# A change to a kernel

A Trainium2 kernel in Tile for eight cores. Each change is traced through the code before it is run; then its result is given, and at the end why.

## The inputs

From the reference program:

~~~python
kernel_name = 'mk_prb_d1_jaxref_r4_728603'
~~~

The reference program's inputs, by name, type and shape, before any split over the cores:

~~~text
L0_attn_x: bfloat16 [16, 1024, 256]
L0_attn_log_A: bfloat16 [256, 32]
L0_attn_B_w: bfloat16 [32, 256]
L0_attn_B_b: bfloat16 [32]
L0_attn_C_w: bfloat16 [32, 256]
L0_attn_C_b: bfloat16 [32]
L0_attn_D_skip: bfloat16 [256]
L0_attn_dt_w: bfloat16 [256, 256]
L0_attn_dt_b: bfloat16 [256]
L0_ffn_wg: bfloat16 [256, 8]
L0_ffn_w1: bfloat16 [8, 256, 1024]
L0_ffn_b1: bfloat16 [8, 1024]
L0_ffn_w2: bfloat16 [8, 1024, 256]
L0_ffn_b2: bfloat16 [8, 256]
~~~

## The kernel

This version passes the check below. Lines that stand in the diff are not repeated here, as marked.

~~~python
import numpy as np
import concourse.bass as bass
import concourse.tile as tile
from concourse import mybir
from concourse.kernels.custom_comms.mesh import tile_mesh_allgather_device
BF = mybir.dt.bfloat16
F32 = mybir.dt.float32
I32 = mybir.dt.int32
U32 = mybir.dt.uint32
ACTF = mybir.ActivationFunctionType
OP = mybir.AluOpType
AX = mybir.AxisListType
NCORE = 8
S = 1024
D = 256
NST = 32
E = 8
H = 1024
NT = 16
CAP = 4096
NSLOT_T = 39
NG = 4
GN = NST // NG
def input_shard_spec():
    return {"L0_attn_x": (("core_a", "core_b", "hbm"), None, None)}
def kernel(tc: tile.TileContext, ins: dict, outs: list) -> None:
    nc = tc.nc
    x = ins["L0_attn_x"]
    out = outs[0]
    groups = [list(range(NCORE))]
    eye = np.eye(128, dtype=np.float32)
    ident_d = nc.inline_tensor(eye, name="c_ident")
    upper_d = nc.inline_tensor(np.triu(np.ones((128, 128), np.float32), 1), name="c_upper")
    sel_d = nc.inline_tensor(
        np.kron(np.eye(8, dtype=np.float32), np.ones((1, 128), np.float32)), name="c_sel"
    )
    iota8_d = nc.inline_tensor(np.arange(8, dtype=np.float32)[None, :], name="c_iota8")
    iotaj_d = nc.inline_tensor(
        np.repeat(np.arange(40, dtype=np.float32), 8)[None, :], name="c_iotaj"
    )
    before_d = nc.inline_tensor(np.tril(np.ones((8, 8), np.float32), -1), name="c_before")
    from contextlib import ExitStack
    with ExitStack() as stk:
# ... lines 44 to 52 stand in the diff
        psY = stk.enter_context(tc.psum_pool(name="psY", bufs=1))
        psM = stk.enter_context(tc.psum_pool(name="psM", bufs=2))
        def mtile(shape, dt=F32):
            return psM.tile(shape, dt, name="m", tag="m")
        nc.scalar.preload_act_table_set("natural_log_exp_and_others")
        x_sb = big.tile([128, NT, D], BF, name="x_sb")
        for s in range(2):
            for q in range(2):
                eng = nc.sync if q == 0 else nc.scalar
                lo = s * 8 + q * 4
                eng.dma_start(
                    out=x_sb[:, lo : lo + 4, :],
                    in_=x[s, q * 512 : (q + 1) * 512, :].rearrange("(i p) d -> p i d", p=128),
                )
        ident = cst.tile([128, 128], BF, name="ident")
# ... lines 68 to 75 stand in the diff
        nc.sync.dma_start(out=iotaj[:], in_=iotaj_d[0:1, :].rearrange("o (j e) -> o j e", e=8))
        pid = nc.sync.partition_id()
        before = cst.tile([128, 8], F32, name="before")
        nc.sync.dma_start(
            out=before[:],
            in_=before_d[bass.ds(pid, 1), :].partition_broadcast(128).rearrange("p o e -> p (o e)"),
        )
        ones = cst.tile([128, 128], BF, name="ones")
        nc.vector.memset(ones[:], 1.0)
        dtw = tmp.tile([128, 2, D], BF, name="dtw", bufs=1)
        nc.scalar.dma_start(out=dtw[:], in_=ins["L0_attn_dt_w"][:, :].rearrange("(k p) d -> p k d", p=128))
        bcw = tmp.tile([64, D], BF, name="bcw", bufs=1)
        nc.scalar.dma_start(out=bcw[0:32, :], in_=ins["L0_attn_B_w"][:, :])
        nc.scalar.dma_start(out=bcw[32:64, :], in_=ins["L0_attn_C_w"][:, :])
        wg = cst.tile([128, 2, E], BF, name="wg")
        nc.sync.dma_start(out=wg[:], in_=ins["L0_ffn_wg"][:, :].rearrange("(k p) e -> p k e", p=128))
        dtb = cst.tile([128, 2], BF, name="dtb")
        nc.sync.dma_start(out=dtb[:], in_=ins["L0_attn_dt_b"][:].rearrange("(k p) -> p k", p=128))
        dsk = cst.tile([128, 2], BF, name="dsk")
        nc.sync.dma_start(out=dsk[:], in_=ins["L0_attn_D_skip"][:].rearrange("(k p) -> p k", p=128))
        cb = cst.tile([32, 1], BF, name="cb")
        nc.sync.dma_start(out=cb[:], in_=ins["L0_attn_C_b"][:].rearrange("(p o) -> p o", o=1))
        bb = cst.tile([128, NST], BF, name="bb")
        nc.sync.dma_start(
            out=bb[:],
            in_=ins["L0_attn_B_b"][:].rearrange("(o n) -> o n", o=1).partition_broadcast(128).rearrange("p o n -> p (o n)"),
        )
        logA = tmp.tile([128, 2, NST], BF, name="logA", bufs=1)
        nc.sync.dma_start(out=logA[:], in_=ins["L0_attn_log_A"][:, :].rearrange("(k p) n -> p k n", p=128))
        negA = cst.tile([128, 2, NST], F32, name="negA")
        nc.scalar.activation(negA[:], logA[:], ACTF.Exp)
        nc.vector.tensor_scalar(negA[:], negA[:], -1.0, None, OP.mult)
        dtb_f = cst.tile([128, 2], F32, name="dtb_f")
        nc.vector.tensor_copy(dtb_f[:], dtb[:])
        cb_f = cst.tile([32, 1], F32, name="cb_f")
        nc.vector.tensor_copy(cb_f[:], cb[:])
        eps = cst.tile([128, 1], F32, name="eps")
        nc.vector.memset(eps[:], 1e-5)
        wT = cst.tile([128, 2, D], BF, name="wT")
        bcT = cst.tile([128, 2, 64], BF, name="bcT")
        pt = mtile([128, 2, D], BF)
        for k in range(2):
            for m in range(2):
                nc.tensor.transpose(pt[:, k, m * 128 : (m + 1) * 128], dtw[:, m, k * 128 : (k + 1) * 128], ident[:])
        nc.scalar.copy(wT[:], pt[:])
        pt = mtile([128, 2, 64], BF)
        for k in range(2):
            nc.tensor.transpose(pt[:, k, :], bcw[:, k * 128 : (k + 1) * 128], ident[0:64, 0:64])
        nc.scalar.copy(bcT[:], pt[:])
        diagD = cst.tile([128, 2, 128], BF, name="diagD")
        dsk_f = cst.tile([128, 2], F32, name="dsk_f")
        nc.vector.tensor_copy(dsk_f[:], dsk[:])
        for k in range(2):
            nc.vector.tensor_scalar(diagD[:, k, :], ident[:], dsk_f[:, k : k + 1], None, OP.mult)
        mv = cst.tile([128, NT, 2], F32, name="mv")
# ... lines 131 to 223 stand in the diff
                out=dg[:],
                in_=b_sb[:, s * 8 : (s + 1) * 8, n : n + 1].to_broadcast([128, 8, 128]),
                pattern=[[0, 8], [1, 128]],
                compare_op=OP.is_equal,
                fill=0.0,
# ... lines 229 to 239 stand in the diff
                    lhsT=wTok[:, s * 8 + j, hf * 128 : (hf + 1) * 128],
                    rhs=dg[:, j, :],
# ... lines 242 to 277 stand in the diff
                    nc.tensor.matmul(
                        pl[:, j, :], lhsT=xT[:, k, j * 128 : (j + 1) * 128], rhs=wg[:, k, :], start=k == 0, stop=k == 1
# ... lines 280 to 428 stand in the diff
            nc.scalar.copy(o[:], p[:])
# ... lines 430 to 493 stand in the diff
~~~

## The check

Each version is built for the chip and then run in the instruction-level simulator with its race detector on. The run must end, and the outputs must be finite and agree with the reference within bounds. A version can fail by a data race, a semaphore race, a deadlock, NaN or inf, wrong values, a read of memory that it has not written, or a refusal by the build. The simulator fills memory that was never written with NaN and refuses most reads of bytes that still belong to an earlier tile. Tile gives a tile its slot at its first write; tiles of one tag take their slots in the order in which the code first writes them, while other ready work may be reordered; a deadlock over slots is found when the kernel is built.

## Change 1, to the kernel above

~~~diff
--- before.py
+++ after.py
@@ -44,9 +44,9 @@
         cst = stk.enter_context(tc.tile_pool(name="cst", bufs=1))
         big = stk.enter_context(tc.tile_pool(name="big", bufs=1))
         tmp = stk.enter_context(tc.tile_pool(name="tmp", bufs=2))
-        rep = stk.enter_context(tc.tile_pool(name="rep", bufs=GN + 4))
+        rep = stk.enter_context(tc.tile_pool(name="rep", bufs=GN + 2))
         lop = stk.enter_context(tc.tile_pool(name="lop", bufs=3))
-        ysp = stk.enter_context(tc.tile_pool(name="ysp", bufs=2 * NG + 2))
+        ysp = stk.enter_context(tc.tile_pool(name="ysp", bufs=2 * NG + 1))
         ffp = stk.enter_context(tc.tile_pool(name="ffp", bufs=2))
         dr = stk.enter_context(tc.tile_pool(name="dr", bufs=1, space=bass.MemoryType.DRAM))
         psU = stk.enter_context(tc.psum_pool(name="psU", bufs=2))
@@ -68,8 +68,9 @@
         nc.gpsimd.dma_start(out=ident[:], in_=ident_d[:, :])
         upper = cst.tile([128, 128], BF, name="upper")
         nc.gpsimd.dma_start(out=upper[:], in_=upper_d[:, :])
-        sel = cst.tile([8, 1024], BF, name="sel")
-        nc.gpsimd.dma_start(out=sel[:], in_=sel_d[:, :])
+        sel = cst.tile([128, 1024], BF, name="sel")
+        nc.vector.memset(sel[:], 0.0)
+        nc.gpsimd.dma_start(out=sel[0:8, :], in_=sel_d[:, :])
         iota8 = cst.tile([128, 8], F32, name="iota8")
         nc.sync.dma_start(out=iota8[:], in_=iota8_d[0:1, :].partition_broadcast(128).rearrange("p o e -> p (o e)"))
         iotaj = cst.tile([1, 40, 8], F32, name="iotaj")
@@ -131,93 +132,97 @@
         rstd = cst.tile([128, NT], F32, name="rstd")
         xn = big.tile([128, NT, D], BF, name="xn")
         xnT = big.tile([128, 2, NT * 128], BF, name="xnT")
-        def layer_norm(s):
-            for i in range(s * 8, s * 8 + 8):
+        def stats(lo, hi):
+            for i in range(lo, hi):
                 st = tmp.tile([128, nc.vector.BN_STATS_DIM], F32, name="bnst", bufs=4)
                 nc.vector.bn_stats(st[:], x_sb[:, i, :])
                 nc.vector.bn_aggr(mv[:, i, :], st[:])
-            sl = slice(s * 8, s * 8 + 8)
             lv = tmp.tile([128, 8], F32, name="lv")
-            nc.scalar.activation(lv[:], mv[:, sl, 1], ACTF.Ln, bias=eps[:])
-            nc.scalar.activation(rstd[:, sl], lv[:], ACTF.Exp, scale=-0.5)
-            for i in range(s * 8, s * 8 + 8):
+            nc.scalar.activation(lv[:, 0 : hi - lo], mv[:, lo:hi, 1], ACTF.Ln, bias=eps[:])
+            nc.scalar.activation(rstd[:, lo:hi], lv[:, 0 : hi - lo], ACTF.Exp, scale=-0.5)
+        def normalise(lo, hi):
+            for i in range(lo, hi):
                 nc.vector.tensor_scalar(
                     xn[:, i, :], x_sb[:, i, :], mv[:, i, 0:1], rstd[:, i : i + 1], OP.subtract, OP.mult
                 )
-            for k in range(2):
-                p = mtile([128, 1024], BF)
-                for j in range(8):
+        def flip(dst, src, lo):
+            p = mtile([128, 2, 512], BF)
+            for k in range(2):
+                for j in range(4):
                     nc.tensor.transpose(
-                        p[:, j * 128 : (j + 1) * 128], xn[:, s * 8 + j, k * 128 : (k + 1) * 128], ident[:]
+                        p[:, k, j * 128 : (j + 1) * 128], src[:, lo + j, k * 128 : (k + 1) * 128], ident[:]
                     )
-                nc.scalar.copy(xnT[:, k, s * 1024 : (s + 1) * 1024], p[:])
+            nc.scalar.copy(dst[:, :, lo * 128 : (lo + 4) * 128], p[:])
         dt = big.tile([128, 2, NT * 128], F32, name="dt")
         wTok = big.tile([128, NT, D], BF, name="wTok")
         b_sb = big.tile([128, NT, NST], BF, name="b_sb")
-        c_dram = dr.tile([2, NST, S], BF, name="c_dram")
-        def project(s):
-            cols = slice(s * 1024, (s + 1) * 1024)
-            for hf in range(2):
-                z = psU.tile([128, 1024], F32, name="z", tag="u")
-                for nb in range(2):
-                    for k in range(2):
-                        nc.tensor.matmul(
-                            z[:, nb * 512 : (nb + 1) * 512],
-                            lhsT=wT[:, k, hf * 128 : (hf + 1) * 128],
-                            rhs=xnT[:, k, s * 1024 + nb * 512 : s * 1024 + (nb + 1) * 512],
-                            start=k == 0,
-                            stop=k == 1,
-                        )
-                a = lop.tile([128, 1024], F32, name="sp_a", tag="abar")
-                nc.scalar.activation(a[:], z[:], ACTF.Abs, bias=dtb_f[:, hf : hf + 1])
-                nc.scalar.activation(a[:], a[:], ACTF.Exp, scale=-1.0)
-                nc.scalar.activation(a[:], a[:], ACTF.Ln, bias=1.0)
-                r = lop.tile([128, 1024], F32, name="sp_r", tag="abar")
+        c_dram = [dr.tile([NST, S], BF, name="c_dram%d" % s) for s in range(2)]
+        def proj_bc(s):
+            pb = mtile([128, 8, NST])
+            for j in range(8):
+                for k in range(2):
+                    nc.tensor.matmul(
+                        pb[:, j, :],
+                        lhsT=xnT[:, k, s * 1024 + j * 128 : s * 1024 + (j + 1) * 128],
+                        rhs=bcT[:, k, 0:32],
+                        start=k == 0,
+                        stop=k == 1,
+                    )
+            nc.vector.tensor_tensor(
+                b_sb[:, s * 8 : (s + 1) * 8, :], pb[:],
+                bb[:].unsqueeze(1).to_broadcast([128, 8, NST]), OP.add,
+            )
+            c_sb = tmp.tile([32, 1024], BF, name="c_sb", bufs=1)
+            for nb in range(2):
+                pc = mtile([32, 512])
+                for k in range(2):
+                    nc.tensor.matmul(
+                        pc[:],
+                        lhsT=bcT[:, k, 32:64],
+                        rhs=xnT[:, k, s * 1024 + nb * 512 : s * 1024 + (nb + 1) * 512],
+                        start=k == 0,
+                        stop=k == 1,
+                    )
+                nc.vector.tensor_scalar(
+                    c_sb[:, nb * 512 : (nb + 1) * 512], pc[:], cb_f[:, 0:1], None, OP.add
+                )
+            nc.sync.dma_start(out=c_dram[s][:, :], in_=c_sb[:])
+        def proj_dt(s, hf, nb):
+            c0 = s * 1024 + nb * 512
+            cols = slice(c0, c0 + 512)
+            z = mtile([128, 512])
+            for k in range(2):
+                nc.tensor.matmul(
+                    z[:], lhsT=wT[:, k, hf * 128 : (hf + 1) * 128], rhs=xnT[:, k, cols], start=k == 0, stop=k == 1
+                )
+            a = tmp.tile([128, 512], F32, name="sp_a")
+            r = tmp.tile([128, 512], F32, name="sp_r")
+            nc.scalar.activation(a[:], z[:], ACTF.Abs, bias=dtb_f[:, hf : hf + 1])
+            if s == 0:
                 nc.vector.tensor_scalar(r[:], z[:], dtb_f[:, hf : hf + 1], 0.0, OP.add, OP.max)
-                eng = nc.vector if s == 0 else nc.gpsimd
-                eng.tensor_tensor(dt[:, hf, cols], r[:], a[:], OP.add)
-                w = lop.tile([128, 1024], BF, name="w", tag="h")
-                eng.tensor_tensor(w[:], dt[:, hf, cols], xnT[:, hf, cols], OP.mult)
-                p = mtile([128, 8, 128], BF)
-                for j in range(8):
-                    nc.tensor.transpose(p[:, j, :], w[:, j * 128 : (j + 1) * 128], ident[:])
-                nc.scalar.copy(wTok[:, s * 8 : (s + 1) * 8, hf * 128 : (hf + 1) * 128], p[:])
-                if hf == 0:
-                    pb = mtile([128, 8, NST])
-                    for j in range(8):
-                        for k in range(2):
-                            nc.tensor.matmul(
-                                pb[:, j, :],
-                                lhsT=xnT[:, k, s * 1024 + j * 128 : s * 1024 + (j + 1) * 128],
-                                rhs=bcT[:, k, 0:32],
-                                start=k == 0,
-                                stop=k == 1,
-                            )
-                    nc.vector.tensor_tensor(
-                        b_sb[:, s * 8 : (s + 1) * 8, :], pb[:],
-                        bb[:].unsqueeze(1).to_broadcast([128, 8, NST]), OP.add,
-                    )
-                    c_sb = tmp.tile([32, 1024], BF, name="c_sb")
-                    for nb in range(2):
-                        pc = mtile([32, 512])
-                        for k in range(2):
-                            nc.tensor.matmul(
-                                pc[:],
-                                lhsT=bcT[:, k, 32:64],
-                                rhs=xnT[:, k, s * 1024 + nb * 512 : s * 1024 + (nb + 1) * 512],
-                                start=k == 0,
-                                stop=k == 1,
-                            )
-                        nc.vector.tensor_scalar(
-                            c_sb[:, nb * 512 : (nb + 1) * 512], pc[:], cb_f[:, 0:1], None, OP.add
-                        )
-                    nc.sync.dma_start(out=c_dram[s, :, :], in_=c_sb[:])
+            else:
+                nc.scalar.activation(r[:], z[:], ACTF.Relu, bias=dtb_f[:, hf : hf + 1])
+            nc.scalar.activation(a[:], a[:], ACTF.Exp, scale=-1.0)
+            nc.scalar.activation(a[:], a[:], ACTF.Ln, bias=1.0)
+            eng = nc.vector if s == 0 else nc.gpsimd
+            eng.tensor_tensor(dt[:, hf, cols], r[:], a[:], OP.add)
+            w = tmp.tile([128, 512], BF, name="w")
+            eng.tensor_tensor(w[:], dt[:, hf, cols], xnT[:, hf, cols], OP.mult)
+            return w
+        def proj_w(s, hf, nb, w):
+            p = mtile([128, 4, 128], BF)
+            for j in range(4):
+                nc.tensor.transpose(p[:, j, :], w[:, j * 128 : (j + 1) * 128], ident[:])
+            lo = s * 8 + nb * 4
+            nc.scalar.copy(wTok[:, lo : lo + 4, hf * 128 : (hf + 1) * 128], p[:])
         y_parts = {}
+        reps = {}
+        cost = {"P": 0.0, "D": 0.0}
         def rep_tiles(s, n):
             cr = rep.tile([128, 1024], BF, name="cr")
             nc.sync.dma_start(
                 out=cr[:],
-                in_=c_dram[s, n : n + 1, :].partition_broadcast(128).rearrange("p o t -> p (o t)"),
+                in_=c_dram[s][n : n + 1, :].partition_broadcast(128).rearrange("p o t -> p (o t)"),
             )
             dg = rep.tile([128, 8, 128], BF, name="dg")
             nc.gpsimd.affine_select(
@@ -229,11 +234,23 @@
                 base=0,
                 channel_multiplier=-1,
             )
-            return cr, dg
-        def unit(s, hf, n, cr, dg, y, first, last, on_dve):
-            ab = lop.tile([128, 1024], F32, name="ab", tag="abar")
-            nc.scalar.activation(ab[:], dt[:, hf, s * 1024 : (s + 1) * 1024], ACTF.Exp, scale=negA[:, hf, n : n + 1])
+            cost["P"] += 1.05
+            reps[s, n] = cr, dg
+        units = [
+            (s, g, hf, g * GN + q)
+            for s in range(2) for g in range(NG) for hf in range(2) for q in range(GN)
+        ]
+        NU = len(units)
+        ab, uu, hh, hcs, ys_ps = {}, {}, {}, {}, {}
+        def emit_a(i):
+            s, g, hf, n = units[i]
+            t = lop.tile([128, 1024], F32, name="ab", tag="abar", bufs=4)
+            nc.scalar.activation(t[:], dt[:, hf, s * 1024 : (s + 1) * 1024], ACTF.Exp, scale=negA[:, hf, n : n + 1])
+            ab[i] = t
+        def emit_u(i):
+            s, g, hf, n = units[i]
             u = psU.tile([128, 1024], F32, name="u", tag="u")
+            dg = reps[s, n][1]
             for j in range(8):
                 nc.tensor.matmul(
                     u[:, j * 128 : (j + 1) * 128],
@@ -242,36 +259,54 @@
                     start=True,
                     stop=True,
                 )
-            h = lop.tile([128, 1024], BF, name="h", tag="h")
-            nc.vector.tensor_tensor_scan(h[:], ab[:], u[:], 0.0, OP.mult, OP.add)
-            hc = lop.tile([128, 1024], BF, name="hc", tag="hc")
-            (nc.vector if on_dve else nc.gpsimd).tensor_tensor(hc[:], h[:], cr[:], OP.mult)
+            uu[i] = u
+        def emit_s(i):
+            h = lop.tile([128, 1024], BF, name="h", tag="h", bufs=4)
+            nc.vector.tensor_tensor_scan(h[:], ab.pop(i)[:], uu.pop(i)[:], 0.0, OP.mult, OP.add)
+            hh[i] = h
+            cost["D"] += 2.19
+        def emit_h(i, eng):
+            s, g, hf, n = units[i]
+            hc = lop.tile([128, 1024], BF, name="hc", tag="hc", bufs=4)
+            eng.tensor_tensor(hc[:], hh.pop(i)[:], reps[s, n][0][:], OP.mult)
+            hcs[i] = hc
+        def emit_n(i):
+            s, g, hf, n = units[i]
+            q = n - g * GN
+            if q == 0:
+                ys_ps[0] = [psY.tile([128, 512], F32, name="y%d" % nb) for nb in range(2)]
+            hc = hcs.pop(i)
             for nb in range(2):
                 nc.tensor.matmul(
-                    y[:, nb * 512 : (nb + 1) * 512], lhsT=ident[:], rhs=hc[:, nb * 512 : (nb + 1) * 512],
-                    start=first, stop=last,
-                )
+                    ys_ps[0][nb][:], lhsT=ident[:], rhs=hc[:, nb * 512 : (nb + 1) * 512],
+                    start=q == 0, stop=q == GN - 1,
+                )
+            if q == GN - 1:
+                ys = ysp.tile([128, 1024], BF, name="ys")
+                for nb in range(2):
+                    nc.scalar.copy(ys[:, nb * 512 : (nb + 1) * 512], ys_ps[0][nb][:])
+                y_parts[s, hf, g] = ys
         gate = cst.tile([128, NT, 2], F32, name="gate")
         slot = cst.tile([128, NT, 2], I32, name="slot")
         te = cst.tile([1, 40], I32, name="te")
         xd = dr.tile([40 * 128, D], BF, name="xd")
         od = dr.tile([40 * 128, D], BF, name="od")
-        def router():
+        R = {}
+        sh = [128, NT, E]
+        sh4 = [128, NT, 2, E]
+        def r_tile(name, shape, dt_=F32):
+            R[name] = tmp.tile(shape, dt_, name="r_" + name, bufs=1)
+            return R[name]
+        def router_0():
             zero = ffp.tile([128, 1024], BF, name="zero", tag="hT")
-            nc.vector.memset(zero[:], 0.0)
+            nc.gpsimd.memset(zero[:], 0.0)
             nc.sync.dma_start(
                 out=xd[:, :].rearrange("(a p b) d -> p a (b d)", p=128, b=4),
                 in_=zero[:].unsqueeze(1).to_broadcast([128, 10, 1024]),
             )
-            xT = tmp.tile([128, 2, NT * 128], BF, name="xT", bufs=1)
-            for s in range(2):
-                for k in range(2):
-                    p = mtile([128, 1024], BF)
-                    for j in range(8):
-                        nc.tensor.transpose(
-                            p[:, j * 128 : (j + 1) * 128], x_sb[:, s * 8 + j, k * 128 : (k + 1) * 128], ident[:]
-                        )
-                    nc.scalar.copy(xT[:, k, s * 1024 : (s + 1) * 1024], p[:])
+            R["xT"] = big.tile([128, 2, NT * 128], BF, name="xT", tag="xT")
+        def router_1():
+            xT = R["xT"]
             pl = mtile([128, NT + 1, E])
             for j in range(NT):
                 for k in range(2):
@@ -280,149 +315,179 @@
                     )
             for k in range(2):
                 nc.tensor.matmul(pl[:, NT, :], lhsT=ones[:], rhs=wg[:, k, :], start=k == 0, stop=k == 1)
-            cs = tmp.tile([128, E], F32, name="cs")
+            cs = r_tile("cs", [128, E])
             nc.vector.tensor_copy(cs[:], pl[:, NT, :])
-            lg = tmp.tile([128, NT, E], F32, name="lg", bufs=1)
-            t1 = tmp.tile([128, NT, E], F32, name="t1", bufs=1)
-            sh = [128, NT, E]
+            lg = r_tile("lg", sh)
+            t1 = r_tile("t1", sh)
             nc.vector.tensor_tensor(
                 t1[:], mv[:, :, 0:1].to_broadcast(sh), cs[:].unsqueeze(1).to_broadcast(sh), OP.mult
             )
             nc.vector.tensor_tensor(lg[:], pl[:, 0:NT, :], t1[:], OP.subtract)
             nc.vector.tensor_tensor(lg[:], lg[:], rstd[:].unsqueeze(2).to_broadcast(sh), OP.mult)
-            mx = tmp.tile([128, NT, 8], F32, name="mx", bufs=1)
-            ix = tmp.tile([128, NT, 8], U32, name="ix", bufs=1)
-            for j in range(NT):
-                nc.vector.max(mx[:, j, :], lg[:, j, :])
-                nc.vector.max_index(ix[:, j, :], mx[:, j, :], lg[:, j, :])
-            ed = tmp.tile([128, NT], F32, name="ed", bufs=1)
+            r_tile("mx", [128, NT, 8])
+            r_tile("ix", [128, NT, 8], U32)
+            cost["D"] += 0.9
+        def router_2(lo):
+            for j in range(lo, lo + 8):
+                nc.vector.max(R["mx"][:, j, :], R["lg"][:, j, :])
+            for j in range(lo, lo + 8):
+                nc.vector.max_index(R["ix"][:, j, :], R["mx"][:, j, :], R["lg"][:, j, :])
+            cost["D"] += 1.25
+        def router_3():
+            mx, ix = R["mx"], R["ix"]
+            ed = r_tile("ed", [128, NT])
             nc.vector.tensor_tensor(ed[:], mx[:, :, 1], mx[:, :, 0], OP.subtract)
             nc.scalar.activation(ed[:], ed[:], ACTF.Exp)
-            den = tmp.tile([128, NT], F32, name="den", bufs=1)
-            nc.vector.tensor_scalar(den[:], ed[:], 1.0, None, OP.add)
-            nc.vector.reciprocal(den[:], den[:])
-            ixf = tmp.tile([128, NT, 2], F32, name="ixf", bufs=1)
+            ixf = r_tile("ixf", [128, NT, 2])
             nc.vector.tensor_copy(ixf[:], ix[:, :, 0:2])
-            mask = tmp.tile([128, NT, 2, E], BF, name="mask", bufs=1)
+            mask = r_tile("mask", sh4, BF)
             for k in range(2):
                 nc.vector.tensor_tensor(
                     mask[:, :, k, :], iota8[:].unsqueeze(1).to_broadcast(sh),
                     ixf[:, :, k : k + 1].to_broadcast(sh), OP.is_equal,
                 )
+            den = r_tile("den", [128, NT])
+            nc.vector.tensor_scalar(den[:], ed[:], 1.0, None, OP.add)
+            nc.vector.reciprocal(den[:], den[:])
             pp = mtile([128, 2, NT, 2 * E])
+            R["pp"] = pp
             mflat = mask[:].rearrange("p i k e -> p (i k e)")
             nc.tensor.matmul(pp[:, 0, :, :].rearrange("p i c -> p (i c)"), lhsT=upper[:], rhs=mflat, start=True, stop=True)
             nc.tensor.matmul(pp[:, 1, :, :].rearrange("p i c -> p (i c)"), lhsT=ones[:], rhs=mflat, start=True, stop=True)
-            tot = tmp.tile([128, NT, 2 * E], F32, name="tot", bufs=1)
-            nc.vector.tensor_copy(tot[:], pp[:, 1, :, :])
+            tot = r_tile("tot", [128, NT, 2 * E])
+            pre = r_tile("pre", sh4)
+            nc.scalar.copy(tot[:], pp[:, 1, :, :])
+            nc.scalar.copy(pre[:].rearrange("p i k e -> p i (k e)"), pp[:, 0, :, :])
+            cost["D"] += 1.0
+        def router_4():
+            tot, pre = R["tot"], R["pre"]
             cum = tot
             for lv, stp in enumerate((1, 2, 4, 8)):
-                nx = tmp.tile([128, NT, 2 * E], F32, name="cum%d" % (lv % 2), bufs=1)
+                nx = tmp.tile([128, NT, 2 * E], F32, name="cum%d" % (lv % 2), tag="cum%d" % (lv % 2), bufs=1)
                 nc.vector.tensor_copy(nx[:, 0:stp, :], cum[:, 0:stp, :])
                 nc.vector.tensor_tensor(nx[:, stp:, :], cum[:, stp:, :], cum[:, : NT - stp, :], OP.add)
                 cum = nx
-            grand = tmp.tile([128, 2, E], F32, name="grand", bufs=1)
+            grand = r_tile("grand", [128, 2, E])
             nc.vector.tensor_copy(grand[:], cum[:, NT - 1, :].rearrange("p (k e) -> p k e", k=2))
-            pre = tmp.tile([128, NT, 2, E], F32, name="pre", bufs=1)
             pref = pre[:].rearrange("p i k e -> p i (k e)")
-            nc.vector.tensor_tensor(pref, cum[:], tot[:], OP.subtract)
-            nc.vector.tensor_tensor(pref, pp[:, 0, :, :], pref, OP.add)
-            every = tmp.tile([128, 8, 2 * E], F32, name="every", bufs=1)
+            nc.vector.tensor_tensor(pref, pref, cum[:], OP.add)
+            nc.vector.tensor_tensor(pref, pref, tot[:], OP.subtract)
+            every = r_tile("every", [128, 8, 2 * E])
             tile_mesh_allgather_device(
                 tc, every[:], grand[:].rearrange("p k e -> p (k e)"), "R p f -> S p R f", replica_groups=groups
             )
-            ne = tmp.tile([128, E], F32, name="ne", bufs=1)
+            cost["D"] += 2.3
+        def router_5():
+            grand, pre, mask = R["grand"], R["pre"], R["mask"]
+            ne = r_tile("ne", [128, E])
             nc.vector.tensor_tensor(ne[:], grand[:, 0, :], grand[:, 1, :], OP.add)
             nc.vector.tensor_scalar(ne[:], ne[:], 127.0, None, OP.add)
-            nti = tmp.tile([128, E], I32, name="nti", bufs=1)
+            nti = r_tile("nti", [128, E], I32)
             nc.vector.tensor_copy(nti[:], ne[:])
             nc.vector.tensor_single_scalar(nti[:], nti[:], 7, OP.arith_shift_right)
-            ntf = tmp.tile([128, E], F32, name="ntf", bufs=1)
+            ntf = r_tile("ntf", [128, E])
             nc.vector.tensor_copy(ntf[:], nti[:])
-            one8 = tmp.tile([128, E], F32, name="one8", bufs=1)
+            one8 = r_tile("one8", [128, E])
             nc.vector.memset(one8[:], 1.0)
-            inc = tmp.tile([128, E], F32, name="inc", bufs=1)
+            inc = r_tile("inc", [128, E])
             nc.vector.tensor_tensor_scan(inc[:], one8[:], ntf[:], 0.0, OP.mult, OP.add)
-            off = tmp.tile([128, 2, E], F32, name="off", bufs=1)
+            off = r_tile("off", [128, 2, E])
             nc.vector.tensor_tensor(off[:, 0, :], inc[:], ntf[:], OP.subtract)
             nc.vector.tensor_scalar(off[:, 0, :], off[:, 0, :], 128.0, None, OP.mult)
             nc.vector.tensor_tensor(off[:, 1, :], off[:, 0, :], grand[:, 0, :], OP.add)
-            sh4 = [128, NT, 2, E]
-            t2 = tmp.tile([128, NT, 2, E], F32, name="t2", bufs=1)
+            t2 = tmp.tile(sh4, F32, name="t2", tag="cum0", bufs=1)
             nc.vector.tensor_tensor(t2[:], pre[:], off[:].unsqueeze(1).to_broadcast(sh4), OP.add)
             nc.vector.tensor_tensor(t2[:], t2[:], mask[:], OP.mult)
-            slf = tmp.tile([128, NT, 2], F32, name="slf", bufs=1)
+            slf = r_tile("slf", [128, NT, 2])
             nc.vector.tensor_reduce(slf[:], t2[:], axis=AX.X, op=OP.add)
             nc.vector.tensor_copy(slot[:], slf[:])
-            tge = tmp.tile([1, 40, 8], F32, name="tge", bufs=1)
+            tge = r_tile("tge", [1, 40, 8])
             nc.vector.tensor_tensor(tge[:], iotaj[:], inc[0:1, :].unsqueeze(1).to_broadcast([1, 40, 8]), OP.is_ge)
-            tef = tmp.tile([1, 40], F32, name="tef", bufs=1)
+            tef = r_tile("tef", [1, 40])
             nc.vector.tensor_reduce(tef[:], tge[:], axis=AX.X, op=OP.add)
             nc.vector.tensor_scalar(tef[:], tef[:], 7.0, None, OP.min)
             nc.vector.tensor_copy(te[:], tef[:])
-            for j in range(NT):
-                for k in range(2):
-                    nc.gpsimd.indirect_dma_start(
-                        out=xd[:, :],
-                        out_offset=bass.IndirectOffsetOnAxis(ap=slot[:, j, k : k + 1].bitcast(U32), axis=0),
-                        in_=xn[:, j, :],
-                        in_offset=None,
-                    )
-            tv = tmp.tile([128, 8, 2 * E], F32, name="tv", bufs=1)
+            cost["D"] += 3.0
+        def scatter(j):
+            for k in range(2):
+                nc.gpsimd.indirect_dma_start(
+                    out=xd[:, :],
+                    out_offset=bass.IndirectOffsetOnAxis(ap=slot[:, j, k : k + 1].bitcast(U32), axis=0),
+                    in_=xn[:, j, :],
+                    in_offset=None,
+                )
+            cost["P"] += 1.95
+        def router_6():
+            every, pre, mask, ed, den = (R[k] for k in ("every", "pre", "mask", "ed", "den"))
+            tv = r_tile("tv", [128, 8, 2 * E])
             nc.vector.tensor_tensor(tv[:], every[:], before[:].unsqueeze(2).to_broadcast([128, 8, 2 * E]), OP.mult)
-            gp = tmp.tile([128, 2, E], F32, name="gp", bufs=1)
+            gp = r_tile("gp", [128, 2, E])
             nc.vector.tensor_reduce(
                 gp[:].rearrange("p k e -> p (k e)"), tv[:].rearrange("p r c -> p c r"), axis=AX.X, op=OP.add
             )
-            all0 = tmp.tile([128, E], F32, name="all0", bufs=1)
+            all0 = r_tile("all0", [128, E])
             nc.vector.tensor_reduce(all0[:], every[:, :, 0:E].rearrange("p r e -> p e r"), axis=AX.X, op=OP.add)
             nc.vector.tensor_tensor(gp[:, 1, :], gp[:, 1, :], all0[:], OP.add)
             nc.vector.tensor_tensor(pre[:], pre[:], gp[:].unsqueeze(1).to_broadcast(sh4), OP.add)
             nc.vector.tensor_tensor(pre[:], pre[:], mask[:], OP.mult)
-            loc = tmp.tile([128, NT, 2], F32, name="loc", bufs=1)
+            loc = r_tile("loc", [128, NT, 2])
             nc.vector.tensor_reduce(loc[:], pre[:], axis=AX.X, op=OP.add)
             nc.vector.tensor_scalar(loc[:], loc[:], float(CAP), None, OP.is_lt)
             nc.vector.tensor_tensor(gate[:, :, 0], den[:], loc[:, :, 0], OP.mult)
             nc.vector.tensor_tensor(ed[:], ed[:], den[:], OP.mult)
             nc.vector.tensor_tensor(gate[:, :, 1], ed[:], loc[:, :, 1], OP.mult)
+            cost["D"] += 1.8
         w1, b1, w2, b2 = (ins["L0_ffn_" + k] for k in ("w1", "b1", "w2", "b2"))
-        def ffn_tile(j):
+        bias_t = [cst.tile([128, 128 + D], BF, name="bias%d" % k) for k in range(2)]
+        for t in bias_t:
+            nc.vector.memset(t[:], 0.0)
+        row0 = cst.tile([128, 128], BF, name="row0")
+        nc.vector.memset(row0[:], 0.0)
+        nc.vector.memset(row0[0:1, :], 1.0)
+        F = {}
+        def ffn_load(j):
             ev = nc.sync.value_load(te[0:1, j : j + 1], min_val=0, max_val=7)
             w1s = ffp.tile([128, 2, H], BF, name="w1s")
             nc.sync.dma_start(out=w1s[:], in_=w1[bass.ds(ev, 1), :, :].rearrange("o (k p) h -> p (o k) h", p=128))
             w2s = ffp.tile([128, 8, D], BF, name="w2s")
             nc.sync.dma_start(out=w2s[:], in_=w2[bass.ds(ev, 1), :, :].rearrange("o (k p) d -> p (o k) d", p=128))
-            b1s = ffp.tile([8, 128], BF, name="b1s")
-            nc.sync.dma_start(out=b1s[:], in_=b1[bass.ds(ev, 1), :].rearrange("o (k p) -> (o k) p", p=128))
-            b2s = ffp.tile([1, D], BF, name="b2s")
-            nc.sync.dma_start(out=b2s[:], in_=b2[bass.ds(ev, 1), :])
+            bs = bias_t[j % 2]
+            nc.sync.dma_start(out=bs[0:8, 0:128], in_=b1[bass.ds(ev, 1), :].rearrange("o (k p) -> (o k) p", p=128))
+            nc.sync.dma_start(out=bs[0:1, 128:], in_=b2[bass.ds(ev, 1), :])
             xg = ffp.tile([128, D], BF, name="xg")
             nc.sync.dma_start(out=xg[:], in_=xd[j * 128 : (j + 1) * 128, :])
+            F[j] = [w1s, w2s, bs, xg]
+        def ffn_flip(j):
+            xg = F[j][3]
             p = mtile([128, 2, 128], BF)
             for k in range(2):
                 nc.tensor.transpose(p[:, k, :], xg[:, k * 128 : (k + 1) * 128], ident[:])
             xgT = ffp.tile([128, 2, 128], BF, name="xgT")
             nc.scalar.copy(xgT[:], p[:])
             hT = ffp.tile([128, 8, 128], BF, name="hT")
-            for q in range(2):
-                p = mtile([128, 4, 128])
-                nc.tensor.matmul(
-                    p[:].rearrange("p a b -> p (a b)"), lhsT=b1s[:], rhs=sel[:, q * 512 : (q + 1) * 512],
-                    start=True, stop=False, skip_group_check=True,
-                )
-                for c in range(4):
-                    for k in range(2):
-                        nc.tensor.matmul(
-                            p[:, c, :],
-                            lhsT=w1s[:, k, (q * 4 + c) * 128 : (q * 4 + c + 1) * 128],
-                            rhs=xgT[:, k, :],
-                            start=False,
-                            stop=k == 1 and c == 3,
-                            skip_group_check=True,
-                        )
-                nc.scalar.activation(hT[:, q * 4 : (q + 1) * 4, :], p[:], ACTF.Relu)
+            F[j] += [xgT, hT]
+        def ffn_up(j, q):
+            w1s, w2s, bs, xg, xgT, hT = F[j]
+            p = mtile([128, 4, 128])
+            nc.tensor.matmul(
+                p[:].rearrange("p a b -> p (a b)"), lhsT=bs[:, 0:128], rhs=sel[:, q * 512 : (q + 1) * 512],
+                start=True, stop=False, skip_group_check=True,
+            )
+            for c in range(4):
+                for k in range(2):
+                    nc.tensor.matmul(
+                        p[:, c, :],
+                        lhsT=w1s[:, k, (q * 4 + c) * 128 : (q * 4 + c + 1) * 128],
+                        rhs=xgT[:, k, :],
+                        start=False,
+                        stop=k == 1 and c == 3,
+                        skip_group_check=True,
+                    )
+            nc.scalar.activation(hT[:, q * 4 : (q + 1) * 4, :], p[:], ACTF.Relu)
+        def ffn_down(j):
+            w1s, w2s, bs, xg, xgT, hT = F.pop(j)
             p = mtile([128, D])
-            nc.tensor.matmul(p[:], lhsT=ones[0:1, :], rhs=b2s[:], start=True, stop=False)
+            nc.tensor.matmul(p[:], lhsT=row0[:], rhs=bs[:, 128:], start=True, stop=False)
             for c in range(8):
                 nc.tensor.matmul(p[:], lhsT=hT[:, c, :], rhs=w2s[:, c, :], start=False, stop=c == 7)
             o = ffp.tile([128, D], BF, name="o_sb")
@@ -430,64 +495,179 @@
             nc.sync.dma_start(out=od[j * 128 : (j + 1) * 128, :], in_=o[:])
         mine = [dr.tile([S, D], BF, name="mine%d" % s) for s in range(2)]
         every_out = [dr.tile([NCORE, S, D], BF, name="every_out%d" % s) for s in range(2)]
-        def finish(s):
-            of = ffp.tile([128, 8, D], BF, name="of", bufs=1)
-            for j in range(8):
-                i = s * 8 + j
-                p = mtile([128, D])
-                nc.tensor.matmul(p[:], lhsT=ident[:], rhs=x_sb[:, i, :], start=True, stop=False, skip_group_check=True)
-                for hf in range(2):
+        of = {}
+        gath = {}
+        def gather(i):
+            for k in range(2):
+                go = ffp.tile([128, D], BF, name="go", bufs=6)
+                nc.gpsimd.indirect_dma_start(
+                    out=go[:],
+                    out_offset=None,
+                    in_=od[:, :],
+                    in_offset=bass.IndirectOffsetOnAxis(ap=slot[:, i, k : k + 1].bitcast(U32), axis=0),
+                )
+                dgt = ffp.tile([128, 128], BF, name="dgt", bufs=6)
+                nc.scalar.activation(dgt[:], ident[:], ACTF.Copy, scale=gate[:, i, k : k + 1])
+                gath[i, k] = go, dgt
+            cost["P"] += 1.95
+        def stem(i):
+            s, j = divmod(i, 8)
+            if s not in of:
+                if not of:
+                    both = big.tile([128, 2, 8, D], BF, name="both", tag="xT")
+                    of[0], of[1] = both[:, 0, :, :], both[:, 1, :, :]
+            gs = range(NG) if s == 0 else range(NG - 1)
+            p = mtile([128, D])
+            nc.tensor.matmul(p[:], lhsT=ident[:], rhs=x_sb[:, i, :], start=True, stop=False, skip_group_check=True)
+            for hf in range(2):
+                nc.tensor.matmul(
+                    p[:, hf * 128 : (hf + 1) * 128], lhsT=xnT[:, hf, i * 128 : (i + 1) * 128], rhs=diagD[:, hf, :],
+                    start=False, stop=False, skip_group_check=True,
+                )
+            for hf in range(2):
+                for g in gs:
                     nc.tensor.matmul(
-                        p[:, hf * 128 : (hf + 1) * 128], lhsT=xnT[:, hf, i * 128 : (i + 1) * 128], rhs=diagD[:, hf, :],
-                        start=False, stop=False, skip_group_check=True,
+                        p[:, hf * 128 : (hf + 1) * 128],
+                        lhsT=y_parts[s, hf, g][:, j * 128 : (j + 1) * 128],
+                        rhs=ident[:],
+                        start=False, stop=hf == 1 and g == gs[-1], skip_group_check=True,
                     )
-                for k in range(2):
-                    go = ffp.tile([128, D], BF, name="go", bufs=4)
-                    nc.gpsimd.indirect_dma_start(
-                        out=go[:],
-                        out_offset=None,
-                        in_=od[:, :],
-                        in_offset=bass.IndirectOffsetOnAxis(ap=slot[:, i, k : k + 1].bitcast(U32), axis=0),
-                    )
-                    dgt = ffp.tile([128, 128], BF, name="dgt", bufs=4)
-                    nc.scalar.activation(dgt[:], ident[:], ACTF.Copy, scale=gate[:, i, k : k + 1])
-                    nc.tensor.matmul(p[:], lhsT=dgt[:], rhs=go[:], start=False, stop=False, skip_group_check=True)
-                for hf in range(2):
-                    for g in range(NG):
-                        nc.tensor.matmul(
-                            p[:, hf * 128 : (hf + 1) * 128],
-                            lhsT=y_parts[s, hf, g][:, j * 128 : (j + 1) * 128],
-                            rhs=ident[:],
-                            start=False, stop=hf == 1 and g == NG - 1, skip_group_check=True,
-                        )
-                nc.scalar.copy(of[:, j, :], p[:])
-            nc.sync.dma_start(out=mine[s][:, :].rearrange("(j p) d -> p j d", p=128), in_=of[:])
+            nc.scalar.copy(of[s][:, j, :], p[:])
+        def experts(i):
+            s, j = divmod(i, 8)
+            p = mtile([128, D])
+            nc.tensor.matmul(p[:], lhsT=ident[:], rhs=of[s][:, j, :], start=True, stop=False, skip_group_check=True)
+            for k in range(2):
+                go, dgt = gath.pop((i, k))
+                nc.tensor.matmul(p[:], lhsT=dgt[:], rhs=go[:], start=False, stop=k == 1, skip_group_check=True)
+            nc.scalar.copy(of[s][:, j, :], p[:])
+        def total_last(j, g):
+            p = mtile([128, D])
+            nc.tensor.matmul(p[:], lhsT=ident[:], rhs=of[1][:, j, :], start=True, stop=False, skip_group_check=True)
+            for hf in range(2):
+                nc.tensor.matmul(
+                    p[:, hf * 128 : (hf + 1) * 128],
+                    lhsT=y_parts[1, hf, g][:, j * 128 : (j + 1) * 128],
+                    rhs=ident[:],
+                    start=False, stop=hf == 1, skip_group_check=True,
+                )
+            nc.scalar.copy(of[1][:, j, :], p[:])
+        def send(s):
+            nc.sync.dma_start(out=mine[s][:, :].rearrange("(j p) d -> p j d", p=128), in_=of[s])
             tile_mesh_allgather_device(tc, every_out[s][:, :, :], mine[s][:, :], replica_groups=groups)
             nc.sync.dma_start(
                 out=out[:, :, :].rearrange("(r s) t d -> s r t d", s=2)[s],
                 in_=every_out[s][:, :, :],
             )
-        layer_norm(0)
-        project(0)
-        layer_norm(1)
-        project(1)
-        work = [router] + [lambda j=j: ffn_tile(j) for j in range(NSLOT_T)]
-        done0 = False
-        count = 0
-        for s in range(2):
-            for g in range(NG):
-                reps = {n: rep_tiles(s, n) for n in range(g * GN, (g + 1) * GN)}
-                for hf in range(2):
-                    y = psY.tile([128, 1024], F32, name="y")
-                    for q, n in enumerate(range(g * GN, (g + 1) * GN)):
-                        unit(s, hf, n, *reps[n], y, q == 0, q == GN - 1, count % 5 == 4)
-                        count += 1
-                        if count >= 4 and count % 2 == 0 and work:
-                            work.pop(0)()
-                        elif not work and s == 1 and not done0:
-                            done0 = True
-                            finish(0)
-                    ys = ysp.tile([128, 1024], BF, name="ys")
-                    nc.scalar.copy(ys[:], y[:])
-                    y_parts[s, hf, g] = ys
-        finish(1)
+        ET = mybir.EngineType
+        todo = {}
+        def at(i, fn, *args):
+            todo.setdefault(i, []).append((fn, args))
+        F0 = 24
+        for lo in (8, 12):
+            at(1 if lo == 8 else 2, flip, xnT, xn, lo)
+        at(0, router_0)
+        for q in range(4):
+            at(1 + q, lambda q=q: flip(R["xT"], x_sb, q * 4))
+        at(5, router_1)
+        at(6, router_2, 0)
+        at(7, router_2, 8)
+        at(8, router_3)
+        at(9, router_4)
+        at(11, router_5)
+        for j in range(NT):
+            at(12 + j // 2, scatter, j)
+        at(14, router_6)
+        ws = {}
+        steps = 20
+        for hf in range(2):
+            for nb in range(2):
+                def dt1(hf=hf, nb=nb):
+                    ws[hf, nb] = proj_dt(1, hf, nb)
+                    cost["P"] += 2.5
+                at(steps, dt1)
+                at(steps + 2, lambda hf=hf, nb=nb: proj_w(1, hf, nb, ws.pop((hf, nb))))
+                steps += 4
+        at(40, proj_bc, 1)
+        for j in range(NSLOT_T):
+            f = F0 + 2 * j
+            at(f - 2, ffn_load, j)
+            at(f - 1, ffn_flip, j)
+            at(f, ffn_up, j, 0)
+            at(f, ffn_up, j, 1)
+            at(f + 1, ffn_down, j)
+        G0 = F0 + 2 * NSLOT_T + 2
+        for j in range(NT):
+            at(G0 + j, gather, j)
+            at(G0 + j + 2, experts, j)
+            at(67 + j if j < 8 else 115 + (j - 8) // 2, stem, j)
+        at(G0 + 10, send, 0)
+        with tc.manual_schedule(engines={ET.PE, ET.Activation, ET.DVE, ET.Pool}):
+            stats(0, 4)
+            stats(4, 8)
+            normalise(0, 4)
+            flip(xnT, xn, 0)
+            normalise(4, 8)
+            flip(xnT, xn, 4)
+            w00 = proj_dt(0, 0, 0)
+            w01 = proj_dt(0, 0, 1)
+            proj_bc(0)
+            proj_w(0, 0, 0, w00)
+            proj_w(0, 0, 1, w01)
+            rep_tiles(0, 0)
+            rep_tiles(0, 1)
+            emit_a(0)
+            emit_a(1)
+            emit_u(0)
+            emit_u(1)
+            stats(8, 16)
+            emit_a(2)
+            w10 = proj_dt(0, 1, 0)
+            w11 = proj_dt(0, 1, 1)
+            proj_w(0, 1, 0, w10)
+            proj_w(0, 1, 1, w11)
+            for n in range(2, GN):
+                rep_tiles(0, n)
+            cost["P"] = cost["D"] = 0.0
+            late = []
+            lag = []
+            for i in range(NU):
+                s, g, hf, n = units[i]
+                emit_s(i)
+                for fn in late:
+                    fn()
+                late = []
+                if cost["P"] + 2.08 <= cost["D"] + 1.0:
+                    emit_h(i, nc.gpsimd)
+                    cost["P"] += 2.08
+                else:
+                    late.append(lambda i=i: emit_h(i, nc.vector))
+                    cost["D"] += 0.61
+                if i == 1:
+                    normalise(8, 16)
+                if i + 3 < NU:
+                    emit_a(i + 3)
+                if i >= 2:
+                    emit_n(i - 2)
+                if i + 2 < NU:
+                    emit_u(i + 2)
+                q = i % (2 * GN)
+                nxt = i // (2 * GN) + 1
+                if nxt < 2 * NG:
+                    s2, g2 = divmod(nxt, NG)
+                    if 5 <= q < 7:
+                        rep_tiles(s2, g2 * GN + q - 5)
+                    elif 9 <= q < 15:
+                        rep_tiles(s2, g2 * GN + q - 7)
+                for fn, args in todo.pop(i, []):
+                    fn(*args)
+            for fn in late:
+                fn()
+            emit_n(NU - 2)
+            emit_n(NU - 1)
+            for i in sorted(todo):
+                for fn, args in todo[i]:
+                    fn(*args)
+            for j in range(8):
+                total_last(j, NG - 1)
+            send(1)
~~~

### Trace

1. Hunks in order.
   - Pools: `rep` 12→10 slots per tag (GN = 32/4 = 8), `ysp` 10→9.
   - `sel` grows to 128 partitions, with a memset and then a DMA into rows 0..7.
   - Layer norm is split into `stats`/`normalise`/`flip`. Projection is split into `proj_bc`/`proj_dt`/`proj_w`. `c_dram` becomes two tiles.
   - Units become `emit_a/u/s/h/n`; `abar`, `h` and `hc` get 4 slots, and psY holds `y0` and `y1`.
   - The router is cut into seven parts, and `xT` moves to `big` under tag `xT`.
   - FFN biases go into persistent `bias_t`, and a constant tile `row0` is added. `finish` becomes `gather`/`stem`/`experts`/`total_last`/`send`, with `of` held in tile `both`, tag `xT`.
   - A `todo` table places these by loop index, inside `manual_schedule` for PE, Activation, DVE and Pool.

2. Space, in bytes per partition, each tile rounded up to 32.
   - big: five tiles of 8192, plus dt 16384 and b_sb 1024, make 58368.
   - rep 10·4096 = 40960. lop 16384+8192+8192 = 32768. ysp 9·2048 = 18432.
   - ffp: hT 4096, w1s and w2s 16384, xg/xgT/o_sb 3072, go 3072, dgt 1536, together 28160.
   - tmp: 14144 for setup and projection, 10048 for the router, together 24192. cst: 8928.
   - Sum 211808. The Trainium skill's SBUF page gives about 208 KiB usable, so about 1,000 bytes remain. Anything the collective helper takes is not printed.
   - PSUM: psU 2·2 banks, psY 2, psM 2, total 8.

3. Do ten `rep` slots suffice? With ten slots, tile t finds one free at the latest when tiles 0 to t-10 are released. At q = 9 the eleventh tile needs tile 0, whose last `cr` reader is unit 8's `emit_h`. That is emitted in loop 8, or through `late` in loop 9 ahead of `rep_tiles`. At q = 14 the sixteenth tile needs tile 5, read by unit 13 no later than loop 14's `late`. In the next group, q = 5 needs tile 6, done with unit 14. No cycle appears.

4. `ysp`: `emit_n(i - 2)` writes a `ys` at loops 9, 17, ..., 65 (eight for s = 0), then 73 and 81. The tenth, at 81, reuses the first slot, whose last reader is `stem(7)` at 67+7 = 74. The readers precede the reuse.

5. The unit pipeline.
   - Loop 0: `emit_s(0)` uses ab 0 and u 0, then `emit_a(3)` and `emit_u(2)` follow, so at most three `ab` and two `u` are live.
   - A late `hc` of unit i is emitted in loop i+1, and `emit_n(i)` in loop i+2.
   - `y0`/`y1` are copied out at q = 7, before the next q = 0 write.

6. Does the second sequence's projection come in time? `normalise(8, 16)` runs in loop 1 ahead of that loop's `flip(xnT, xn, 8)`. `dt1` runs at 20, 24, 28 and 32, `proj_w` at 22..34, and `proj_bc(1)` at 40. The first readers are `rep_tiles(1, 0)` at 53, `emit_a(64)` at 61 and `emit_u(64)` at 62. Every writer is earlier.

7. Router: part 4 computes `pre` + cum - tot, as before. `t2` takes tag `cum0`, whose old tile was last read at lv = 3. Scatters fill steps 12..19, and `ffn_load(0)` reads `xd` at 22.

8. FFN: `bs` row 0..7 × `sel` gives b1, and `row0` × `bs[:, 128:]` gives b2. The remaining rows are zero from the memsets. `ffn_load(j+2)` at 24+2j+2 follows `ffn_down(j)` at 24+2j+1, so the reuse of `bias_t[j % 2]` and of the two `w1s` slots comes after the reads. The last `ffn_down(38)` is at 24+76+1 = 101.

9. The tail's positions: `G0 = F0 + 2 * NSLOT_T + 2` = 24+78+2 = 104. The loop places `at(G0 + j, gather, j)`, `at(G0 + j + 2, experts, j)` and `at(67 + j if j < 8 else 115 + (j - 8) // 2, stem, j)`.
   - j = 0: stem 67, gather 104, experts 106.
   - j = 7: stem 74, experts 113. `send(0)` at 114 is after it.
   - j = 8: gather 112, experts 114, stem 115.
   - j = 9: experts 115, stem 115; `experts` is appended first.
   - j = 10: experts 116, stem 116; again `experts` is first.
   - j = 11: experts 117, stem 116.
   - j = 15: experts 121, stem 118.

10. Does anything fill `of[1][:, 0, :]` before step 114? `experts(8)` issues `nc.tensor.matmul(p[:], lhsT=ident[:], rhs=of[s][:, j, :], start=True, ...)` with s = 1, j = 0. The writers of `of[1][:, 0, :]` are `stem(8)` at 115, the copy closing `experts(8)` itself, and `total_last(0, 3)` after the loop. `stem(0)` at 67 creates `both` and the two views, so there is no KeyError, but `stem(0)`..`stem(7)` write `of[0]` alone. No memset covers `both`.

11. Could Tile reorder this into the right order? A dependency is formed from access history in traced order. With the read traced first, `stem(8)`'s copy becomes a later write that waits for the earlier accessors. The manual schedule also covers PE and Activation. Nothing supplies the missing data.

12. What lies in those bytes? `both` takes tag `xT` in `big`, bufs 1. The slot held the router's `xT`, fully written by four `flip` calls and last read by `router_1` at step 5. `both` took the slot at `stem(0)` and never wrote its second half. The matmul therefore meets bytes left by an earlier tile. Rows 9 and 10 do the same at 115 and 116.

13. Were the read allowed, `stem(8)`'s copy would then overwrite `of[1][:, 0, :]` and drop the experts' share, giving wrong values for blocks 8, 9 and 10. That is later than the read.

14. Ranking: the early read in `experts(8)` is certain on every schedule, since its only prior writer comes one step later. Space is tight but adds up under the limit, and the slot rotations close. The forecast is that the simulator stops at the read of unwritten `both` bytes that hold `xT` data.

Verdict before the run: it reads memory that it has not written, or goes out of bounds (chance of passing: 3 in 100).

### Result

The version read memory that it had not written, or went out of bounds.

~~~text
concourse.bass_interp.WorkerFailure: Worker process crashed during simulation: 1 (exit code 1), 2 (exit code 1), 3 (exit code 1), 4 (exit code 1), 5 (exit code 1), 6 (exit code 1), 7 (exit code 1), 8 (exit code 1)
Worker 1 raised RuntimeError: Attempt to read data for sbuf tensor both_3510 (id: 553) accessed memory that's potentially conflicting with
- xT_478 (line 307, id: 98)
(The other workers' errors are in this exception's `raised`, and on stderr.)
~~~

## Trying a fix

Step 10 found this. `both_3510` is the tile behind `of`, and `xT_478` is the earlier `xT`-tag tile in its slot. The repair must put `stem(j)` before `experts(j)` for blocks 8, 9 and 10, but not before `y_parts[1, 1, 2]` exists, at loop 113.

~~~diff
--- before.py
+++ after.py
@@ -601,5 +601,5 @@
             at(G0 + j, gather, j)
             at(G0 + j + 2, experts, j)
-            at(67 + j if j < 8 else 115 + (j - 8) // 2, stem, j)
+            at(67 + j if j < 8 else 113 + (j - 8) // 2, stem, j)
         at(G0 + 10, send, 0)
         with tc.manual_schedule(engines={ET.PE, ET.Activation, ET.DVE, ET.Pool}):
~~~

Stems 8 to 15 now run at 113 to 116, experts at 114 to 121, so every block of `of[1]` is written before it is read. `emit_n(111)` precedes the step-113 work and fills `y_parts[1, 1, 2]`, so no key is missing. No tile is added and the space total stands. The remaining risk is a later fault that the early stop hid: bf16 rounding of the repeated sums, or the last gather. Chance of passing: 84 in 100.

The patched version passed the check.

By the code every block's `stem` now comes before its `experts`, and the pass bears this out; the patched version was not run on a chip. The patch cures the fault and keeps the whole change. It gives up slack: `stem(8)` and `stem(9)` sit in loop 113, the first in which `y_parts[1, 1, 2]` exists. Registering `stem` ahead of `experts`, from step 114, would also serve. The other hunks passed together, none tested alone.

## Why change 1 failed

The deciding rule comes from the check as stated: most reads of bytes that still belong to an earlier tile are refused, and this matmul's read is one of them. A tile's slot is given at its first write as a whole, so filling `of[0]` leaves the half behind `of[1]` as it was.

Before the change, `finish` summed every term of a block in one PSUM tile and copied it to `of` once. Nothing read `of` back before its DMA, so no order between two parts could be wrong.

A chip would be harmed too, by the code (not run): for i = 8, 9 and 10, `stem(i)` would overwrite the result of `experts(i)`, losing the experts' share of those blocks.

The trace in hindsight. The forecast before the first run was right, and steps 9, 10 and 12 decided it. Step 13 names the copy of `stem(8)` alone, which writes block 8 only; the experts' share of blocks 9 and 10 would be lost to the copies of `stem(9)` and `stem(10)`. The recounts agree: 211808 bytes against about 208 KiB, `ys` at 9 to 65 and then 73 and 81, `ffn_down(38)` at 101. The run reached simulation, so the build accepted the space, including whatever the collective helper takes, which step 2 could not see. The slot rotations in steps 3 to 5 and the bias reuse in step 8 stand in the patched version too, and the later fault that the try's forecast allowed for did not appear.

To carry over. When a function is split into steps placed by an index table, compute for every index the step of producer and consumer, and for equal steps the order of registration, above all at the branch where the placing formula changes.
